# Two-layer attention, chunked MLPs, role adapters and layer norm, four batches

A Trainium2 kernel in raw Bass, and a series of changes to it. Each change is traced through the code, then its result is given.

The kernel first folds weight pairs into four products stored in `folded`, then runs four rounds, each taking one layer and a group of two batches through attention, two chunked MLPs, a role-selected adapter and a layer norm. In the rounds SP streams weight pieces into a two-slot staging buffer, ACT rounds matmul operands into a high part, DVE subtracts to get the low part, and PE's `tile` forms each product from three matmuls into the eight PSUM banks. The activations stay resident in `xs`, one half per group, and `pc` holds softmax rows, accumulators and, in the last round, squares. Engines are ordered by counting semaphores such as `mm_done`, `acc_added`, `stat_done`, `centred` and `squared`, whose thresholds are a per-round base plus an offset. The layer norm of rounds 0 to 2 runs inside the next round's `attend`, and the last round's norm runs in closing code with `last_stat` on PE.

## The inputs

The reference program's inputs, by name, type and shape:

~~~text
x: float32 [4, 512, 512]
itok_B_17_1546: int32 [4]
itok_B_1_2: int32 [4]
_lenS: int32 [4]
L0_cond_Wq: float32 [512, 512]
L0_cond_Wk: float32 [512, 512]
L0_cond_Wv: float32 [512, 512]
L0_cond_Wp: float32 [512, 512]
L0_cond_bp: float32 [512]
L0_cond_cW1: float32 [512, 2048]
L0_cond_cb1: float32 [2048]
L0_cond_cW2: float32 [2048, 512]
L0_cond_cb2: float32 [512]
L0_cond_mW1: float32 [1024, 2048]
L0_cond_mb1: float32 [2048]
L0_cond_mW2: float32 [2048, 512]
L0_cond_mb2: float32 [512]
L1_cond_W_down: float32 [3, 512, 256]
L1_cond_b_down: float32 [3, 256]
L1_cond_W_up: float32 [3, 256, 512]
L1_cond_b_up: float32 [3, 512]
L1_cond_gamma: float32 [3, 512]
L1_cond_beta: float32 [3, 512]
L2_cond_Wq: float32 [512, 512]
L2_cond_Wk: float32 [512, 512]
L2_cond_Wv: float32 [512, 512]
L2_cond_Wp: float32 [512, 512]
L2_cond_bp: float32 [512]
L2_cond_cW1: float32 [512, 2048]
L2_cond_cb1: float32 [2048]
L2_cond_cW2: float32 [2048, 512]
L2_cond_cb2: float32 [512]
L2_cond_mW1: float32 [1024, 2048]
L2_cond_mb1: float32 [2048]
L2_cond_mW2: float32 [2048, 512]
L2_cond_mb2: float32 [512]
L3_cond_W_down: float32 [3, 512, 256]
L3_cond_b_down: float32 [3, 256]
L3_cond_W_up: float32 [3, 256, 512]
L3_cond_b_up: float32 [3, 512]
L3_cond_ln_w: float32 [3, 512]
L3_cond_ln_b: float32 [3, 512]
~~~

## The kernel

This version passes the check below. Parts that the changes do not touch are left out, as marked.

~~~python
from contextlib import ExitStack
import numpy as np
import concourse.bass as bass
from concourse import mybir
F32, F32R, I32 = mybir.dt.float32, mybir.dt.float32r, mybir.dt.int32
ACT, ALU, AX = mybir.ActivationFunctionType, mybir.AluOpType, mybir.AxisListType
P = 128
D = 512
T = 512
KT = D // P
HID = 2048
HC = 256
MC = HC // P
CH = HID // HC
BATCHES, GROUP, LAYERS, ROLES = 4, 2, 2, 3
ROUNDS = LAYERS * BATCHES // GROUP
EPS = 1e-5
SCALE = float(D) ** -0.5
PIECE = 1024
BP, CB1, CB2, MB1, MB2 = 0, KT, KT + HID // P, 2 * KT + HID // P, 2 * KT + 2 * HID // P
NVEC = 3 * KT + 2 * HID // P
BD, BU, GA, BE = 0, MC, MC + KT, MC + 2 * KT
NAVEC = MC + 3 * KT
CMS_PIECES, MOD_PIECES = 2, 3
PC_A, PC_U = 0, 2
PC_CMS = 4
PC_MOD = PC_CMS + CMS_PIECES * CH
PC_ADA = PC_MOD + MOD_PIECES * CH
PC_ROUND = PC_ADA + 2 * GROUP
FOLDS = 2 * LAYERS
PC_FOLD = 4 * FOLDS
M_Y0, M_V0, M_S0, M_Y1, M_V1, M_T0, M_S1 = range(0, 28, KT)
M_O0, M_T1, M_O1 = (28, 29, 34, 35), 30, (36, 37, 38, 39)
M_CMS = 40
M_CHUNK = GROUP * (MC + KT)
M_MOD = M_CMS + M_CHUNK * CH
M_DOWN = M_MOD + M_CHUNK * CH
M_UP = M_DOWN + GROUP * MC
M_ROUND = M_UP + GROUP * KT
M_FOLD = FOLDS * KT
S_Y0, S_V0, S_Y1, S_V1, S_P0 = range(0, 20, KT)
S_O0, S_P1, S_O1 = (20, 21, 26, 27), 22, (28, 29, 30, 31)
S_CH = 32
S_CMS = S_CH + GROUP * MC * CH
S_MH = S_CMS + GROUP * KT
S_Z = S_MH + GROUP * MC * CH
S_AH = S_Z + GROUP * KT
S_ROUND = S_AH + GROUP * MC
C_CMS = GROUP * KT
C_MOD = C_CMS + GROUP * KT * CH
C_UP = C_MOD + GROUP * KT * CH
C_ROUND = C_UP + GROUP * KT
V0_BANKS = (6, 7, 4, 5)
def build(nc, x_t, codes, roles, fold_w, cms_w, mod_w, ada_w, vecs, avecs, out):
    folded = nc.dram_tensor("folded", (FOLDS, 2, P, PIECE), F32, kind="Internal").ap()
    ctx = ExitStack()
    with ctx:
        def sb(name, shape, dt=F32):
            return ctx.enter_context(nc.sbuf_tensor(name, shape, dt))
        def sem(name):
            return ctx.enter_context(nc.semaphore(name))
# ... lines 62 to 90 left out
        bank = [ctx.enter_context(nc.psum_tensor(f"bank{i}", [P, 512], F32)) for i in range(8)]
# ... lines 92 to 98 left out
        fold_out = [sem("fold_out0"), sem("fold_out1")]
        x_in = [sem("x_in0"), sem("x_in1")]
        small_in, role_in, avec_in = sem("small_in"), sem("role_in"), sem("avec_in")
        const_ready, iota_ready, code_ready, hot_ready, cbias_ready, xbias_ready = (
            sem(n) for n in ("const_ready", "iota_ready", "code_ready", "hot_ready", "cbias_ready", "xbias_ready"))
        smax_done, nmax_ready, exp_done, rinv_done, p_ready = (
            sem(n) for n in ("smax_done", "nmax_ready", "exp_done", "rinv_done", "p_ready"))
        raw_ready, acc_added, res_added, z_ready = (
            sem(n) for n in ("raw_ready", "acc_added", "res_added", "z_ready"))
        sum_step, ls_hi_ready, ls_lo_ready, stat_done, centred, squared, std_ready, rstd_ready, scaled, x_final = (
            sem(n) for n in ("sum_step", "ls_hi_ready", "ls_lo_ready", "stat_done", "centred", "squared",
                             "std_ready", "rstd_ready", "scaled", "x_final"))
        out_done = sem("out_done")
        sp_passed, act_passed, dve_passed = sem("sp_passed"), sem("act_passed"), sem("dve_passed")
        def fold_places(f):
            if f % 2 == 0:
                return (vc_hi[:, 0], vc_lo[:, 0]), (vc_hi[:, 1], vc_lo[:, 1])
            return (yp_hi[:, :, :], yp_lo[:, :, :]), (ph_hi[:, :, :], ph_lo[:, :, :])
        def fold_piece(f, q):
            part = fold_places(f)[q // 2]
            return [x[:, 2 * (q % 2):2 * (q % 2) + 2, :].rearrange("p k n -> p (k n)") for x in part]
        def stage(q):
            return staging[:, q % 2, :]
        FOLD_ORDER = (0, 2, 1, 3)
        def fold_stage(n):
            return xs[:, 1, n // 2, 2 * (n % 2):2 * (n % 2) + 2, :].rearrange("p k n -> p (k n)")
        def f32(ap):
            return ap.bitcast(F32)
        def xs_tile(g, b, k):
            return xs[:, bass.ds(g, 1), b, k, :].rearrange("p a n -> p (a n)") if not isinstance(g, int) else xs[:, g, b, k, :]
        def column(t, row, c):
            width = t.shape[2]
            flat = t[:, :, :].rearrange("p r c -> p (r c)")
            at = row * width + c
            return flat[:, at:at + 1] if isinstance(at, int) else flat[:, bass.ds(at, 1)]
        block = ctx.enter_context(nc.Block())
        @block.sync
        def _(sp):
            def load(src, free_at, k):
                sp.wait_ge(w_lo, free_at)
                sp.dma_start(stage(k), src).then_inc(stage_in[k % 2], 16)
            for q in range(PC_FOLD):
                if q >= 4:
                    sp.wait_ge(w_lo, q - 3)
                sp.dma_start(fold_stage(q % 4), fold_w[q - q % 4 + FOLD_ORDER[q % 4]]).then_inc(fold_in[q % 4], 16)
            with sp.Fori(0, ROUNDS) as r:
                base = r * PC_ROUND + PC_FOLD
                layer = r // 2
                for w in range(2):
                    sp.wait_ge(fold_out[w], layer * 16 + 16)
                    sp.sem_inc(sp_passed, 1)
                    for q in range(2):
                        src = folded[bass.ds(layer * 2 + w, 1), q, :, :].rearrange("a p n -> (a p) n")
                        load(src, base + (2 * w + q - 1), q)
                with sp.Fori(0, CH) as c:
                    for q in range(CMS_PIECES):
                        src = cms_w[bass.ds(layer * (CMS_PIECES * CH) + c * CMS_PIECES + q, 1), :, :].rearrange("a p n -> (a p) n")
                        load(src, base + c * CMS_PIECES + (PC_CMS + q - 1), q)
                with sp.Fori(0, CH // 2) as c2:
                    for q in range(2 * MOD_PIECES):
                        src = mod_w[bass.ds(layer * (MOD_PIECES * CH) + c2 * (2 * MOD_PIECES) + q, 1), :, :].rearrange("a p n -> (a p) n")
                        load(src, base + c2 * (2 * MOD_PIECES) + (PC_MOD + q - 1), q)
                sp.wait_ge(role_in, 16)
                for b in range(GROUP):
                    role = sp.value_load(role_sb[0:1, bass.ds((r % 2) * GROUP + b, 1)], min_val=0, max_val=ROLES - 1)
                    for q in range(2):
                        src = ada_w[bass.ds((layer * ROLES + role) * 2 + q, 1), :, :].rearrange("a p n -> (a p) n")
                        load(src, base + (PC_ADA + 2 * b + q - 1), q)
            for g in range(2):
                for n in range(GROUP * KT):
                    sp.wait_ge(x_final, (ROUNDS - 2 + g) * GROUP * KT + n + 1)
                    sp.dma_start(out[g, :, n // KT, n % KT, :], xs[:, g, n // KT, n % KT, :]).then_inc(out_done, 16)
            sp.wait_ge(out_done, 16 * 2 * GROUP * KT)
        @block.gpsimd
        def _(pool):
            pool.memset(ident[:, :], 0.0).then_inc(iota_ready, 1)
            pool.memset(mean_f[:, :], 1.0 / D)
            pool.memset(eps[:, :], EPS)
            pool.iota(feat_i[:, :], pattern=[[P, KT]], base=0, channel_multiplier=1).then_inc(iota_ready, 1)
            pool.wait_ge(iota_ready, 1)
            pool.affine_select(out=ident[:, :], in_=ident[:, :], compare_op=ALU.not_equal, fill=1.0,
                               base=0, pattern=[[-1, P]], channel_multiplier=1).then_inc(const_ready, 1)
        @block.tensor
        def _(pe):
            def tile(dst, parts, ready=None):
                last = len(parts) - 1
                for n, (lh, ll, rh, rl) in enumerate(parts):
                    if ready:
                        ready(n)
                    pe.matmul(dst, lh, rh, start=n == 0, stop=False)
                    pe.matmul(dst, lh, rl, start=False, stop=False)
                    done = pe.matmul(dst, ll, rh, start=False, stop=n == last)
                return done.then_inc(mm_done, 1)
            def slot_w(slot, piece, lo, hi):
                return ring[:, slot, 0, piece, lo:hi], ring[:, slot, 1, piece, lo:hi]
            def fold(f):
                (lh, ll), (rh, rl) = fold_places(f)
                for m in range(KT):
                    if f >= 2:
                        pe.wait_ge(fold_raw, 4 * (f - 2) + m + 1)
                    tile(bank[4 * (f % 2) + m][:, :],
                         [(lh[:, k, m * P:(m + 1) * P], ll[:, k, m * P:(m + 1) * P], rh[:, k, :], rl[:, k, :])
                          for k in range(KT)],
                         (lambda k: pe.wait_ge(w_lo, 4 * f + 2 + k // 2 * 2)) if m == 0 else None)
            def project_y(b, m, dst):
                tile(dst, [(*slot_w(0, k // 2, (k % 2) * D + m * P, (k % 2) * D + (m + 1) * P),
                            xa_hi[:, b, k, :], xa_lo[:, b, k, :]) for k in range(KT)])
            def project_v(b, m, dst):
                tile(dst, [(xa_hi[:, b, k, m * P:(m + 1) * P], xa_lo[:, b, k, m * P:(m + 1) * P],
                            *slot_w(1, k // 2, (k % 2) * D, (k % 2 + 1) * D)) for k in range(KT)])
            def scores(b, m, dst):
                tile(dst, [(yp_hi[:, k, m * P:(m + 1) * P], yp_lo[:, k, m * P:(m + 1) * P],
                            xa_hi[:, b, k, :], xa_lo[:, b, k, :]) for k in range(KT)])
            def transposed(b, j, dst):
                for i in range(KT):
                    done = pe.transpose(dst[:, i * P:(i + 1) * P], pc[:, b, i, j * P:(j + 1) * P], ident[:, :])
                done.then_inc(mm_done, 1)
            def attended(b, m, dst, p_hi, p_lo, ready=None):
                tile(dst, [(vc_hi[:, b, k, m * P:(m + 1) * P], vc_lo[:, b, k, m * P:(m + 1) * P],
                            p_hi[:, k, :], p_lo[:, k, :]) for k in range(KT)], ready)
            def stat(dst, b):
                pe.matmul(dst, mean_w[:, :], ls_hi[:, b, :], start=True, stop=False)
                pe.matmul(dst, mean_w[:, :], ls_lo[:, b, :], start=False, stop=True).then_inc(stat_done, 1)
            def norm_stat(r, what, banks):
                for b in range(GROUP):
                    pe.wait_ge(ls_lo_ready, r * 4 + (2 * what + b + 1))
                    stat(bank[banks[b]][:, :], b)
            def attend(r, before):
# ... lines 227 to 274 left out
                for m in range(KT):
                    pe.wait_ge(lo_ready, s0 + (S_O0[m] + 1))
                    attended(1, m, bank[4 + m][:, :], yp_hi, yp_lo,
                             (lambda k: pe.wait_ge(lo_ready, s0 + (S_P1 + k + 1))) if m == 0 else None)
            def chunk(slot, w_at, h_at, c_at, pieces, inputs, inputs_ready):
                up = pieces - 1
# ... lines 281 to 300 left out
            def mlp(r):
                w0, s0, c0 = r * PC_ROUND + PC_FOLD, r * S_ROUND, r * C_ROUND
                def attn_ready(b, k):
                    if k == 0:
                        pe.wait_ge(lo_ready, s0 + ((S_O0, S_O1)[b][KT - 1] + 1))
                def cms_ready(b, k):
                    if k == KT:
                        pe.wait_ge(lo_ready, s0 + (S_CMS + KT * (b + 1)))
                with pe.Fori(0, CH // 2) as c2:
                    for u in range(2):
                        chunk(u, w0 + c2 * (2 * CMS_PIECES) + (PC_CMS + CMS_PIECES * u),
                              s0 + c2 * (2 * GROUP * MC) + (S_CH + GROUP * MC * u),
                              c0 + c2 * (2 * GROUP * KT) + (C_CMS + GROUP * KT * u),
                              CMS_PIECES, attn_in, attn_ready)
                with pe.Fori(0, CH // 2) as c2:
                    for u in range(2):
                        chunk(u, w0 + c2 * (2 * MOD_PIECES) + (PC_MOD + MOD_PIECES * u),
                              s0 + c2 * (2 * GROUP * MC) + (S_MH + GROUP * MC * u),
                              c0 + c2 * (2 * GROUP * KT) + (C_MOD + GROUP * KT * u),
                              MOD_PIECES, attn_in + cms_in, cms_ready)
            def adapt(r, amid=None):
                w0, s0, c0 = r * PC_ROUND + PC_FOLD, r * S_ROUND, r * C_ROUND
                for b in range(GROUP):
                    pe.wait_ge(w_lo, w0 + (PC_ADA + 2 * b + 1))
                    for m in range(MC):
                        pe.wait_ge(hi_ready, s0 + (S_Z - GROUP * MC + MC * b + m + 1))
                        tile(bank[MC * b + m][:, :],
                             [(*slot_w(b, 0, k * HC + m * P, k * HC + (m + 1) * P), vc_hi[:, b, k, :], vc_lo[:, b, k, :])
                              for k in range(KT)],
                             (lambda k: pe.wait_ge(lo_ready, s0 + (S_Z + KT * b + k + 1))) if m == 0 else None)
                for b in range(GROUP):
                    pe.wait_ge(w_lo, w0 + (PC_ADA + 2 * b + 2))
                    pe.wait_ge(lo_ready, s0 + (S_AH + MC * (b + 1)))
                    for m in range(KT):
                        if b == 0:
                            pe.wait_ge(acc_added, c0 + (C_UP - KT + m + 1))
                        tile(bank[(4 if b == 0 else 0) + m][:, :],
                             [(*slot_w(b, 1, k * D + m * P, k * D + (m + 1) * P),
                               ph_hi[:, MC * b + k, :], ph_lo[:, MC * b + k, :]) for k in range(MC)])
                        if b == 1 and m == 0 and amid:
                            amid()
            def last_stat(what, b):
                r = ROUNDS - 1
                for k in range(KT):
                    n = KT * b + k
                    if what == 0:
                        pe.wait_ge(acc_added, r * C_ROUND + C_UP + n + 1)
                    else:
                        pe.wait_ge(squared, r * (GROUP * KT) + n + 1)
                    pe_in = xs[:, 1, b, k, :] if what == 0 else pc[:, b, k, :]
                    done = pe.matmul(bank[4 + 2 * what + b][:, :], mean_f[:, :], pe_in, start=k == 0, stop=k == KT - 1)
                done.then_inc(stat_done, 1)
            for f in range(FOLDS):
                fold(f)
            pe.wait_ge(const_ready, 2)
            attend(0, None)
            with pe.Fori(0, ROUNDS - 1) as r:
                mlp(r)
                adapt(r)
                attend(r + 1, r)
            mlp(ROUNDS - 1)
            adapt(ROUNDS - 1, lambda: last_stat(0, 0))
            last_stat(0, 1)
            last_stat(1, 0)
            last_stat(1, 1)
        @block.scalar
        def _(act):
            def split_hi(slot, w_at, k, pieces, free_at, first=0):
                act.wait_ge(mm_done, free_at)
                for q in range(first, pieces):
                    half = (w_at + (k + q - (k + q) % 2 - PC_FOLD)) // 2
                    act.wait_ge(stage_in[(k + q) % 2], half * 16 + 16)
                    act.activation(ring[:, slot, 0, q, :], stage(k + q), ACT.Copy).then_inc(w_hi, 1)
            def plain_hi(m_at, src, dst, n=KT):
                for m in range(n):
                    act.wait_ge(mm_done, m_at + (m + 1))
                    act.activation(dst(m), src(m), ACT.Copy).then_inc(hi_ready, 1)
            def exps(r, b, m_at, banks):
                for m in range(KT):
                    at = KT * b + m
                    act.wait_ge(nmax_ready, r * (GROUP * KT) + (at + 1))
                    act.activation(pc[:, b, m, :], banks[m][:, :], ACT.Exp, bias=nmax[:, at:at + 1], scale=SCALE,
                                   accum_out=rsum[:, at:at + 1]).then_inc(exp_done, 1)
            def hidden(m_at, s_at, g_at, bias):
                for j in range(GROUP * MC):
# ... lines 386 to 390 left out
            def x_split(r, b):
                for k in range(KT):
                    act.activation(xa_hi[:, b, k, :], xs_tile(r % 2, b, k), ACT.Copy).then_inc(x_hi, 1)
            def attend(r, before):
                w0, m0, s0 = r * PC_ROUND + PC_FOLD, r * M_ROUND + M_FOLD, r * S_ROUND
                layer = r // 2
                if before is not None:
                    norm_sums(before, 0)
                plain_hi(m0 + M_Y0, lambda m: bank[m][:, :], lambda m: yp_hi[:, m, :])
                x_split(r, 1)
                if before is not None:
                    norm_squares(before)
                    norm_sums(before, 1)
                plain_hi(m0 + M_V0, lambda m: bank[V0_BANKS[m]][:, :], lambda m: vc_hi[:, 0, m, :])
                exps(r, 0, m0 + M_S0, bank[0:4])
                if before is not None:
                    norm_std(before, (6, 7))
                plain_hi(m0 + M_Y1, lambda m: bank[4 + m][:, :], lambda m: yp_hi[:, m, :])
                split_hi(0, w0, PC_CMS, CMS_PIECES, m0 + M_V1)
                plain_hi(m0 + M_V1, lambda m: bank[m][:, :], lambda m: vc_hi[:, 1, m, :])
                plain_hi(m0 + M_T0, lambda m: bank[4 + m][:, :], lambda m: ph_hi[:, m, :])
                exps(r, 1, m0 + M_S1, bank[0:4])
                def attn_hi(b, m):
                    act.wait_ge(mm_done, m0 + ((M_O0, M_O1)[b][m] + 1))
                    act.sem_inc(act_passed, 1)
                    act.activation(xa_hi[:, b, m, :], bank[4 + m][:, :], ACT.Identity,
                                   bias=column(vec, layer, BP + m)).then_inc(hi_ready, 1)
                attn_hi(0, 0)
                attn_hi(0, 1)
                plain_hi(m0 + M_T1, lambda m: bank[m][:, :], lambda m: yp_hi[:, m, :])
                attn_hi(0, 2)
                attn_hi(0, 3)
                for m in range(KT):
                    attn_hi(1, m)
            def mlp(r):
                w0, m0, s0, c0 = r * PC_ROUND + PC_FOLD, r * M_ROUND + M_FOLD, r * S_ROUND, r * C_ROUND
                layer = r // 2
                def chunk(c2, u, per, w_first, m_first, s_first, b_first, pieces_next):
                    m_at = m0 + c2 * (2 * M_CHUNK) + (m_first + M_CHUNK * u)
                    if pieces_next:
                        split_hi(1 - u, w0 + c2 * (2 * per), w_first + per * (u + 1), pieces_next, m_at)
                    hidden(m_at, s0 + c2 * (2 * GROUP * MC) + (s_first + GROUP * MC * u), None,
                           lambda j: column(vec, layer, c2 * (2 * MC) + (b_first + MC * u + j % MC)))
                with act.Fori(0, CH // 2 - 1) as c2:
                    for u in range(2):
                        chunk(c2, u, CMS_PIECES, PC_CMS, M_CMS, S_CH, CB1, CMS_PIECES)
                for u in range(2):
                    chunk(CH // 2 - 1, u, CMS_PIECES, PC_CMS, M_CMS, S_CH, CB1, (CMS_PIECES, MOD_PIECES)[u])
                for n in range(GROUP * KT):
                    act.wait_ge(acc_added, c0 + (C_MOD - GROUP * KT + n + 1))
                    act.activation(vc_hi[:, n // KT, n % KT, :], pc[:, n // KT, n % KT, :], ACT.Identity,
                                   bias=column(cbias, r * 2 + n // KT, n % KT)).then_inc(hi_ready, 1)
                with act.Fori(0, CH // 2 - 1) as c2:
                    for u in range(2):
                        chunk(c2, u, MOD_PIECES, PC_MOD, M_MOD, S_MH, MB1, MOD_PIECES)
                for u in range(2):
                    chunk(CH // 2 - 1, u, MOD_PIECES, PC_MOD, M_MOD, S_MH, MB1, (MOD_PIECES, 2)[u])
            def adapt(r, more):
                w0, m0, s0 = r * PC_ROUND + PC_FOLD, r * M_ROUND + M_FOLD, r * S_ROUND
                g = r % 2
                for b in range(GROUP):
                    for k in range(KT):
                        act.wait_ge(z_ready, r * (GROUP * KT) + (KT * b + k + 1))
                        act.activation(vc_hi[:, b, k, :], xs_tile(g, b, k), ACT.Copy).then_inc(hi_ready, 1)
                    split_hi(1, w0, PC_ADA + 2, b + 1, m0 + M_DOWN, b)
                hidden(m0 + M_DOWN, s0 + S_AH, None, lambda j: column(avec, r * 2 + j // MC, BD + j % MC))
                if more:
                    x_split(r + 1, 0)
                    split_hi(0, w0, PC_ROUND + PC_A, 2, m0 + (M_UP + KT))
                    split_hi(1, w0, PC_ROUND + PC_U, 2, m0 + M_ROUND)
            def norm_sums(r, what):
                for b in range(GROUP):
                    act.wait_ge(sum_step, r * 12 + (6 * what + 3 * b + 3))
                    act.activation(ls_hi[:, b, :], lsum[:, b, :], ACT.Copy).then_inc(ls_hi_ready, 1)
            def norm_squares(r):
                g = r % 2
                for n in range(GROUP * KT):
                    act.wait_ge(centred, r * (GROUP * KT) + (n + 1))
                    if n % KT >= 2:
                        act.wait_ge(sum_step, r * 12 + (6 + 3 * (n // KT) + n % KT - 1))
                    elif n >= KT:
                        act.wait_ge(sum_step, r * 12 + (6 + 3))
                    act.sem_inc(act_passed, 1)
                    act.activation(graw[:, n % 2, :], xs_tile(g, n // KT, n % KT), ACT.Square).then_inc(squared, 1)
            def norm_std(r, banks):
                for b in range(GROUP):
                    act.wait_ge(stat_done, r * 4 + (3 + b))
                    act.activation(lsum[:, b, :], bank[banks[b]][:, :], ACT.Sqrt, bias=eps[:, :]).then_inc(std_ready, 1)
            def fold_hi(f):
                if f >= 2:
                    act.wait_ge(mm_done, KT * (f - 1))
                for n, q in enumerate(FOLD_ORDER):
                    act.wait_ge(fold_in[n], 16 * (f + 1))
                    act.activation(fold_piece(f, q)[0], fold_stage(n), ACT.Copy).then_inc(w_hi, 1)
            def fold_copy(f):
                if f >= 2:
                    act.wait_ge(fold_out[f % 2], 16)
                for m in range(KT):
                    act.wait_ge(mm_done, KT * f + m + 1)
                    act.activation(pc[:, f % 2, m, :], bank[4 * (f % 2) + m][:, :], ACT.Copy).then_inc(fold_raw, 1)
                act.wait_ge(fold_raw, KT * (f + 1))
                act.dma_start(folded[f].rearrange("q p n -> p q n"),
                              pc[:, f % 2, :, :].rearrange("p (q k) n -> p q (k n)", q=2)).then_inc(fold_out[f % 2], 16)
            fold_hi(0)
            act.dma_start(xs[:, 0, :, :, :], x_t[0]).then_inc(x_in[0], 16)
            fold_hi(1)
            act.dma_start(role_sb[:, :], roles).then_inc(role_in, 16)
            act.dma_start(vec[:, :, :], vecs).then_inc(small_in, 16)
            act.dma_start(code_i[:, :], codes.to_broadcast((P, BATCHES))).then_inc(small_in, 16)
            act.wait_ge(role_in, 16)
            for n in range(BATCHES):
                role = act.value_load(role_sb[0:1, n:n + 1], min_val=0, max_val=ROLES - 1)
                for layer in range(LAYERS):
                    act.dma_start(avec[:, BATCHES * layer + n, :],
                                  avecs[bass.ds(role + ROLES * layer, 1), :, :].rearrange("a p n -> (a p) n")).then_inc(avec_in, 16)
            fold_copy(0)
            fold_hi(2)
            fold_copy(1)
            fold_hi(3)
            act.wait_ge(w_lo, PC_FOLD)
            act.dma_start(xs[:, 1, :, :, :], x_t[1]).then_inc(x_in[1], 16)
            act.wait_ge(x_in[0], 16)
            x_split(0, 0)
            fold_copy(2)
            split_hi(0, PC_FOLD, PC_A, 2, KT)
            split_hi(1, PC_FOLD, PC_U, 2, KT)
            fold_copy(3)
            act.wait_ge(x_in[1], 16)
            act.wait_ge(fold_out[0], 16 * LAYERS)
            act.wait_ge(fold_out[1], 16 * LAYERS)
            act.wait_ge(small_in, 32)
            act.wait_ge(avec_in, 16 * LAYERS * BATCHES)
            act.wait_ge(cbias_ready, LAYERS * BATCHES)
            attend(0, None)
            with act.Fori(0, ROUNDS - 1) as r:
                mlp(r)
                adapt(r, True)
                attend(r + 1, r)
            mlp(ROUNDS - 1)
            adapt(ROUNDS - 1, False)
            last = (ROUNDS - 1) * GROUP * KT
            for b in range(GROUP):
                for k in range(KT):
                    act.wait_ge(centred, last + KT * b + k + 1)
                    act.activation(pc[:, b, k, :], xs[:, 1, b, k, :], ACT.Square).then_inc(squared, 1)
            norm_std(ROUNDS - 1, (6, 7))
            for n in range(GROUP * KT):
                act.wait_ge(scaled, last + n + 1)
                row = 2 * (ROUNDS - 1) + n // KT
                act.activation(xs[:, 1, n // KT, n % KT, :], xs[:, 1, n // KT, n % KT, :], ACT.Identity,
                               scale=column(avec, row, GA + n % KT), bias=column(avec, row, BE + n % KT)).then_inc(x_final, 1)
        @block.vector
        def _(dve):
            def split_lo(slot, w_at, k, pieces, first=0):
                for q in range(first, pieces):
                    dve.wait_ge(w_hi, w_at + (k + q + 1))
                    dve.tensor_tensor(ring[:, slot, 1, q, :], stage(k + q), f32(ring[:, slot, 0, q, :]),
                                      ALU.subtract).then_inc(w_lo, 1)
            def plain_lo(s_at, src, hi, lo, n=KT):
                for m in range(n):
                    dve.wait_ge(hi_ready, s_at + (m + 1))
                    dve.tensor_tensor(lo(m), src(m), f32(hi(m)), ALU.subtract).then_inc(lo_ready, 1)
            def softmax(r, b, m_at, banks):
                e0 = r * (GROUP * KT)
                def normalize(m):
                    at = KT * b + m
                    dve.wait_ge(exp_done, e0 + (at + 1))
                    dve.reciprocal(rinv[:, at:at + 1], rsum[:, at:at + 1]).then_inc(rinv_done, 1)
                    dve.wait_ge(rinv_done, e0 + (at + 1))
                    dve.tensor_scalar(pc[:, b, m, :], pc[:, b, m, :], rinv[:, at:at + 1], None, ALU.mult).then_inc(p_ready, 1)
                for m in range(KT):
                    at = KT * b + m
                    dve.wait_ge(mm_done, m_at + (m + 1))
                    dve.reduce_max(smax[:, at:at + 1], banks[m][:, :], AX.X).then_inc(smax_done, 1)
                    dve.wait_ge(smax_done, e0 + (at + 1))
                    dve.tensor_scalar(nmax[:, at:at + 1], smax[:, at:at + 1], -SCALE, None, ALU.mult).then_inc(nmax_ready, 1)
                    if m:
                        normalize(m - 1)
                normalize(KT - 1)
            def zero(b):
                for m in range(KT):
                    dve.memset(pc[:, b, m, :], 0.0).then_inc(acc_added, 1)
            def attend(r, before):
                w0, m0, s0 = r * PC_ROUND + PC_FOLD, r * M_ROUND + M_FOLD, r * S_ROUND
                layer = r // 2
                if before is not None:
                    norm_sums(before)
                    split_lo(1, w0, PC_U, 2)
                plain_lo(s0 + S_Y0, lambda m: bank[m][:, :], lambda m: yp_hi[:, m, :], lambda m: yp_lo[:, m, :])
                x_split(r, 1)
                if before is not None:
                    norm_centre(before, 0)
                    norm_centre(before, 1)
                    norm_square_sums(before)
                plain_lo(s0 + S_V0, lambda m: bank[V0_BANKS[m]][:, :], lambda m: vc_hi[:, 0, m, :], lambda m: vc_lo[:, 0, m, :])
                softmax(r, 0, m0 + M_S0, bank[0:4])
                plain_lo(s0 + S_Y1, lambda m: bank[4 + m][:, :], lambda m: yp_hi[:, m, :], lambda m: yp_lo[:, m, :])
                if before is not None:
                    norm_rstd(before, 0)
                split_lo(0, w0, PC_CMS, CMS_PIECES)
                plain_lo(s0 + S_V1, lambda m: bank[m][:, :], lambda m: vc_hi[:, 1, m, :], lambda m: vc_lo[:, 1, m, :])
                if before is not None:
                    norm_scale(before, 0)
                plain_lo(s0 + S_P0, lambda m: bank[4 + m][:, :], lambda m: ph_hi[:, m, :], lambda m: ph_lo[:, m, :])
                if before is not None:
                    norm_rstd(before, 1)
                    norm_affine(before, 0)
                softmax(r, 1, m0 + M_S1, bank[0:4])
                if before is not None:
                    norm_scale(before, 1)
                def attn_lo(b, m):
                    dve.wait_ge(hi_ready, s0 + ((S_O0, S_O1)[b][m] + 1))
                    dve.scalar_tensor_tensor(xa_lo[:, b, m, :], bank[4 + m][:, :], column(vec, layer, BP + m),
                                             f32(xa_hi[:, b, m, :]), ALU.add, ALU.subtract).then_inc(lo_ready, 1)
                attn_lo(0, 0)
                attn_lo(0, 1)
                plain_lo(s0 + S_P1, lambda m: bank[m][:, :], lambda m: yp_hi[:, m, :], lambda m: yp_lo[:, m, :])
                attn_lo(0, 2)
                attn_lo(0, 3)
                zero(0)
                if before is not None:
                    norm_affine(before, 1)
                for m in range(KT):
                    attn_lo(1, m)
                zero(1)
            def mlp(r):
# ... lines 617 to 634 left out
                def cms_acc(n):
                    return pc[:, n // KT, n % KT, :]
                def mod_acc(n):
                    return xs_tile(g, n // KT, n % KT)
# ... lines 639 to 643 left out
                def clip(n):
                    dve.tensor_scalar(mod_acc(n), mod_acc(n), 0.0, 1.0, ALU.max, ALU.min).then_inc(z_ready, 1)
# ... lines 646 to 653 left out
                for u in range(2):
                    chunk(CH // 2 - 1, u, CMS_PIECES, PC_CMS, M_CMS, S_CH, C_CMS, (CMS_PIECES, MOD_PIECES)[u], cms_acc,
                          after=cms_lo if u else None)
                for n in range(GROUP * KT):
                    b, k = n // KT, n % KT
                    dve.scalar_tensor_tensor(xs_tile(g, b, k), pc[:, b, k, :], column(xbias, r * 2 + b, k),
                                             xs_tile(g, b, k), ALU.add, ALU.add).then_inc(res_added, 1)
                dve.wait_ge(res_added, r * (GROUP * KT) + GROUP * KT)
# ... lines 662 to 665 left out
                for u in range(2):
                    chunk(CH // 2 - 1, u, MOD_PIECES, PC_MOD, M_MOD, S_MH, C_MOD, (MOD_PIECES, 2)[u], mod_acc,
                          clip if u else None, z_lo if u else None)
            def x_split(r, b):
                for k in range(KT):
                    dve.wait_ge(x_hi, r * (GROUP * KT) + (KT * b + k + 1))
                    dve.tensor_tensor(xa_lo[:, b, k, :], xs_tile(r % 2, b, k), f32(xa_hi[:, b, k, :]),
                                      ALU.subtract).then_inc(x_lo, 1)
            def adapt(r, more):
                w0, m0, s0 = r * PC_ROUND + PC_FOLD, r * M_ROUND + M_FOLD, r * S_ROUND
                g = r % 2
                split_lo(1, w0, PC_ADA + 2, 2, 1)
                plain_lo(s0 + S_AH, lambda j: graw[:, j % 2, :], lambda j: ph_hi[:, j, :], lambda j: ph_lo[:, j, :], GROUP * MC)
                if more:
                    x_split(r + 1, 0)
                for b in range(GROUP):
                    for k in range(KT):
                        n = KT * b + k
                        dve.wait_ge(mm_done, m0 + (M_UP + n + 1))
                        dve.scalar_tensor_tensor(xs_tile(g, b, k), bank[(4 if b == 0 else 0) + k][:, :],
                                                 column(avec, r * 2 + b, BU + k), xs_tile(g, b, k),
                                                 ALU.add, ALU.add).then_inc(acc_added, 1)
                    if more and b == 0:
                        split_lo(0, w0, PC_ROUND + PC_A, 2)
            def norm_sum3(r, what, b, terms, ready):
                at = r * 12 + (6 * what + 3 * b)
                for n in range(3):
                    if ready:
                        ready(n)
                    if n:
                        dve.wait_ge(sum_step, at + n)
                    dve.tensor_tensor(lsum[:, b, :], lsum[:, b, :] if n else terms(0), terms(n + 1),
                                      ALU.add).then_inc(sum_step, 1)
            def norm_lo(r, what):
                for b in range(GROUP):
                    dve.wait_ge(ls_hi_ready, r * 4 + (2 * what + b + 1))
                    dve.tensor_tensor(ls_lo[:, b, :], lsum[:, b, :], f32(ls_hi[:, b, :]), ALU.subtract).then_inc(ls_lo_ready, 1)
            def norm_sums(r):
                g = r % 2
                dve.wait_ge(acc_added, r * C_ROUND + C_ROUND)
                for b in range(GROUP):
                    norm_sum3(r, 0, b, lambda k: xs_tile(g, b, k), None)
                norm_lo(r, 0)
            def norm_centre(r, b):
                dve.wait_ge(stat_done, r * 4 + (b + 1))
                for k in range(KT):
                    dve.tensor_tensor(xs_tile(r % 2, b, k), xs_tile(r % 2, b, k), bank[4 + b][:, :],
                                      ALU.subtract).then_inc(centred, 1)
            def norm_square_sums(r):
                for b in range(GROUP):
                    norm_sum3(r, 1, b, lambda k: graw[:, k % 2, :],
                              lambda n: dve.wait_ge(squared, r * (GROUP * KT) + (KT * b + n + 2)))
                norm_lo(r, 1)
            def norm_rstd(r, b):
                dve.wait_ge(std_ready, r * GROUP + (b + 1))
                dve.reciprocal(lsum[:, b, :], lsum[:, b, :]).then_inc(rstd_ready, 1)
            def norm_scale(r, b):
                dve.wait_ge(rstd_ready, r * GROUP + (b + 1))
                for k in range(KT):
                    dve.tensor_tensor(xs_tile(r % 2, b, k), xs_tile(r % 2, b, k), lsum[:, b, :], ALU.mult).then_inc(scaled, 1)
            def norm_affine(r, b):
                for k in range(KT):
                    dve.wait_ge(scaled, r * (GROUP * KT) + (KT * b + k + 1))
                    dve.tensor_scalar(xs_tile(r % 2, b, k), xs_tile(r % 2, b, k), column(avec, r * 2 + b, GA + k),
                                      column(avec, r * 2 + b, BE + k), ALU.mult, ALU.add).then_inc(x_final, 1)
            def fold_lo(f):
                for n, q in enumerate(FOLD_ORDER):
                    dve.wait_ge(w_hi, 4 * f + n + 1)
                    hi, lo = fold_piece(f, q)
                    dve.tensor_tensor(lo, fold_stage(n), f32(hi), ALU.subtract).then_inc(w_lo, 1)
# ... lines 736 to 740 left out
            dve.wait_ge(iota_ready, 2)
            dve.tensor_copy(mean_w[:, :], mean_f[:, :]).then_inc(const_ready, 1)
            dve.tensor_copy(feat_f[:, :], feat_i[:, :]).then_inc(code_ready, 1)
            dve.wait_ge(small_in, 32)
            dve.tensor_copy(code_f[:, :], code_i[:, :]).then_inc(code_ready, 1)
            dve.wait_ge(code_ready, 2)
            for n in range(BATCHES):
                dve.tensor_scalar(hot[:, n, :], feat_f[:, :], code_f[:, n:n + 1], None, ALU.is_equal).then_inc(hot_ready, 1)
            dve.wait_ge(hot_ready, BATCHES)
            for layer in range(LAYERS):
                for n in range(BATCHES):
                    dve.tensor_tensor(cbias[:, BATCHES * layer + n, :], hot[:, n, :], vec[:, layer, CB2:CB2 + KT],
                                      ALU.add).then_inc(cbias_ready, 1)
            dve.wait_ge(cbias_ready, LAYERS * BATCHES)
            for layer in range(LAYERS):
                for n in range(BATCHES):
                    dve.tensor_tensor(xbias[:, BATCHES * layer + n, :], cbias[:, BATCHES * layer + n, :],
                                      vec[:, layer, MB2:MB2 + KT], ALU.add).then_inc(xbias_ready, 1)
            dve.wait_ge(avec_in, 16 * LAYERS * BATCHES)
            dve.wait_ge(xbias_ready, LAYERS * BATCHES)
            attend(0, None)
            with dve.Fori(0, ROUNDS - 1) as r:
                mlp(r)
                adapt(r, True)
                attend(r + 1, r)
            mlp(ROUNDS - 1)
            adapt(ROUNDS - 1, False)
            for b in range(GROUP):
                norm_centre(ROUNDS - 1, b)
            for b in range(GROUP):
                norm_rstd(ROUNDS - 1, b)
                norm_scale(ROUNDS - 1, b)
def _tiles(w, cols=None):
    n = w.shape[0] // P
    return w.reshape(n, P, w.shape[1]).transpose(1, 0, 2).reshape(P, n * w.shape[1])
def _pieces(a):
    return a.reshape(P, -1, PIECE).transpose(1, 0, 2)
def _vector(v):
    return v.reshape(-1, P).T
def kernel(**inputs):
    import concourse.bacc as bacc
# ... lines 782 to 784 left out
    down_up = [("W_down", "b_down", "W_up", "b_up", "gamma", "beta"), ("W_down", "b_down", "W_up", "b_up", "ln_w", "ln_b")]
    x_t = a["x"].reshape(2, GROUP, T, KT, P).transpose(0, 4, 1, 3, 2)
    fold_w, cms_w, mod_w, vecs = [], [], [], []
    for p in cond:
        for left, right in ((a[p + "Wq"].T, a[p + "Wk"].T), (a[p + "Wv"].T, a[p + "Wp"])):
            fold_w += [_pieces(_tiles(left)), _pieces(_tiles(right))]
        for c in range(CH):
            s = slice(c * HC, (c + 1) * HC)
            cms_w += [_pieces(_tiles(a[p + "cW1"][:, s])), _pieces(_tiles(a[p + "cW2"][s]))]
            mod_w += [_pieces(_tiles(a[p + "mW1"][:, s])), _pieces(_tiles(a[p + "mW2"][s]))]
        vecs.append(np.concatenate([_vector(a[p + n]) for n in ("bp", "cb1", "cb2", "mb1", "mb2")], 1))
    ada_w, avecs = [], []
    for p, (wd, bd, wu, bu, ga, be) in zip(ada, down_up):
        for role in range(ROLES):
            ada_w += [_pieces(_tiles(a[p + wd][role])), _pieces(_tiles(a[p + wu][role]))]
            avecs.append(np.concatenate([_vector(a[p + n][role]) for n in (bd, bu, ga, be)], 1))
    arrays = {
        "x_t": x_t,
# ... lines 803 to 810 left out
    args = [nc.dram_tensor(k, v.shape, mybir.dt.from_np(v.dtype), kind="ExternalInput").ap() for k, v in arrays.items()]
    out = nc.dram_tensor("out", (2, P, GROUP, KT, T), F32, kind="ExternalOutput").ap()
# ... lines 813 to 816 left out
~~~

## The check

Each version is built for the chip and then run in the instruction-level simulator with its race detector on. The run must end, and the outputs must be finite and agree with the reference within bounds. A version can fail by a data race (a PSUM bank conflict among them), a semaphore race, a deadlock, NaN or inf, wrong values, a read of memory that it has not written, or a refusal by the build. The simulator fills memory that was never written with NaN and refuses most reads of bytes that still belong to an earlier tile.

## Change 1, to the kernel above

~~~diff
--- before.py
+++ after.py
@@ -337,19 +337,27 @@
                         tile(bank[(4 if b == 0 else 0) + m][:, :],
                              [(*slot_w(b, 1, k * D + m * P, k * D + (m + 1) * P),
                                ph_hi[:, MC * b + k, :], ph_lo[:, MC * b + k, :]) for k in range(MC)])
-                        if b == 1 and m == 0 and amid:
-                            amid()
-            def last_stat(what, b):
+                        if b == 1 and amid:
+                            amid(m)
+            def last_stat(what, b, tiles=range(KT)):
                 r = ROUNDS - 1
-                for k in range(KT):
+                for k in tiles:
                     n = KT * b + k
                     if what == 0:
                         pe.wait_ge(acc_added, r * C_ROUND + C_UP + n + 1)
                     else:
                         pe.wait_ge(squared, r * (GROUP * KT) + n + 1)
-                    pe_in = xs[:, 1, b, k, :] if what == 0 else pc[:, b, k, :]
-                    done = pe.matmul(bank[4 + 2 * what + b][:, :], mean_f[:, :], pe_in, start=k == 0, stop=k == KT - 1)
-                done.then_inc(stat_done, 1)
+                    done = pe.matmul(bank[4 + 2 * what + b][:, :], mean_f[:, :], (pc if what else xs[:, 1])[:, b, k, :],
+                                     start=k == 0, stop=k == KT - 1)
+                    if k == KT - 1:
+                        done.then_inc(stat_done, 1)
+            def last_amid(m):
+                if m == 0:
+                    last_stat(0, 0)
+                else:
+                    last_stat(0, 1, range(m - 1, m) if m < KT - 1 else range(m - 1, KT))
+                if m == 2:
+                    last_stat(1, 0)
             for f in range(FOLDS):
                 fold(f)
             pe.wait_ge(const_ready, 2)
@@ -359,9 +367,7 @@
                 adapt(r)
                 attend(r + 1, r)
             mlp(ROUNDS - 1)
-            adapt(ROUNDS - 1, lambda: last_stat(0, 0))
-            last_stat(0, 1)
-            last_stat(1, 0)
+            adapt(ROUNDS - 1, last_amid)
             last_stat(1, 1)
         @block.scalar
         def _(act):
@@ -472,9 +478,9 @@
                         act.wait_ge(sum_step, r * 12 + (6 + 3))
                     act.sem_inc(act_passed, 1)
                     act.activation(graw[:, n % 2, :], xs_tile(g, n // KT, n % KT), ACT.Square).then_inc(squared, 1)
-            def norm_std(r, banks):
-                for b in range(GROUP):
-                    act.wait_ge(stat_done, r * 4 + (3 + b))
+            def norm_std(r, banks, at=(3, 4)):
+                for b in range(GROUP):
+                    act.wait_ge(stat_done, r * 4 + at[b])
                     act.activation(lsum[:, b, :], bank[banks[b]][:, :], ACT.Sqrt, bias=eps[:, :]).then_inc(std_ready, 1)
             def fold_hi(f):
                 if f >= 2:
@@ -492,7 +498,6 @@
                 act.dma_start(folded[f].rearrange("q p n -> p q n"),
                               pc[:, f % 2, :, :].rearrange("p (q k) n -> p q (k n)", q=2)).then_inc(fold_out[f % 2], 16)
             fold_hi(0)
-            act.dma_start(xs[:, 0, :, :, :], x_t[0]).then_inc(x_in[0], 16)
             fold_hi(1)
             act.dma_start(role_sb[:, :], roles).then_inc(role_in, 16)
             act.dma_start(vec[:, :, :], vecs).then_inc(small_in, 16)
@@ -505,6 +510,7 @@
                                   avecs[bass.ds(role + ROLES * layer, 1), :, :].rearrange("a p n -> (a p) n")).then_inc(avec_in, 16)
             fold_copy(0)
             fold_hi(2)
+            act.dma_start(xs[:, 0, :, :, :], x_t[0]).then_inc(x_in[0], 16)
             fold_copy(1)
             fold_hi(3)
             act.wait_ge(w_lo, PC_FOLD)
@@ -533,7 +539,7 @@
                 for k in range(KT):
                     act.wait_ge(centred, last + KT * b + k + 1)
                     act.activation(pc[:, b, k, :], xs[:, 1, b, k, :], ACT.Square).then_inc(squared, 1)
-            norm_std(ROUNDS - 1, (6, 7))
+            norm_std(ROUNDS - 1, (6, 7), (2, 4))
             for n in range(GROUP * KT):
                 act.wait_ge(scaled, last + n + 1)
                 row = 2 * (ROUNDS - 1) + n // KT
@@ -706,8 +712,8 @@
                 for b in range(GROUP):
                     norm_sum3(r, 0, b, lambda k: xs_tile(g, b, k), None)
                 norm_lo(r, 0)
-            def norm_centre(r, b):
-                dve.wait_ge(stat_done, r * 4 + (b + 1))
+            def norm_centre(r, b, at=None):
+                dve.wait_ge(stat_done, r * 4 + (b + 1 if at is None else at))
                 for k in range(KT):
                     dve.tensor_tensor(xs_tile(r % 2, b, k), xs_tile(r % 2, b, k), bank[4 + b][:, :],
                                       ALU.subtract).then_inc(centred, 1)
@@ -766,7 +772,7 @@
             mlp(ROUNDS - 1)
             adapt(ROUNDS - 1, False)
             for b in range(GROUP):
-                norm_centre(ROUNDS - 1, b)
+                norm_centre(ROUNDS - 1, b, 2 * b + 1)
             for b in range(GROUP):
                 norm_rstd(ROUNDS - 1, b)
                 norm_scale(ROUNDS - 1, b)
~~~

The change spreads the last round's `last_stat` matmuls between the batch 1 tiles of `adapt`, gives `norm_std` and `norm_centre` explicit `stat_done` thresholds, and moves the `x_t[0]` load after `fold_hi(2)`. Two things are to be checked: whether the new `stat_done` thresholds match the order in which `last_stat` now finishes, and whether the `squared` counts awaited inside `last_amid` depend on no later PE tile.

`last_amid` issues `last_stat(0, 0)` at m = 0, one tile of `last_stat(0, 1, ...)` at m = 1 and at m = 2, then `last_stat(1, 0)`, and the last two tiles at m = 3; `last_stat(1, 1)` follows. With `r * 4` = 12, `stat_done` reaches 13 for mean 0, 14 for square 0, 15 for mean 1 and 16 for square 1. `norm_centre` waits for 13 and 15, `norm_std` for 14 and 16, so the thresholds match.

Rounds 0 to 2 leave `squared` and `centred` at 24. At m = 2 PE waits for `squared` 25 with seven of the eight up tiles issued. ACT's closing loop gives that count only after `centred` 25. DVE raises `centred` in the `norm_centre` loop after `adapt(ROUNDS - 1, False)`, whose trip n = 7 first waits for `mm_done` at `m0 + (M_UP + n + 1)`, the eighth tile.

That tile is m = 3 of batch 1, queued behind PE's own wait. PE waits for ACT, ACT for DVE and DVE for PE, so the kernel deadlocks.

Verdict: it deadlocks.

Result: the version deadlocked.

~~~text
DeadlockException: Deadlock detected!
simulate(): machine quiescent with 64 timeline(s) still parked — deadlock:
  core 0 I-3323: parked on DeviceAcquire { device: Engine { engine: PE, component: WAIT_STAGE }, role: OTHER, parts: DeviceParts { mask: 65535, mode: 0 } }
  core 0 I-3323: parked on SemWait { wait: SyncWait { sync_type: semaphore, id: 141, ant_name: Some("squared"), wait_mode: sem_ge_imm, wait_value: Some(25), wait_reg: None }, receive_overhead_ns: 29 }
  core 0 I-3325: parked on DeviceAcquire { device: Engine { engine: PE, component: WAIT_STAGE }, role: OTHER, parts: DeviceParts { mask: 65535, mode: 0 } }
  core 0 I-3327: parked on DeviceAcquire { device: Engine { engine: PE, component: WAIT_STAGE }, role: OTHER, parts: DeviceParts { mask: 65535, mode: 0 } }
[cut]
~~~

## Change 2, to the kernel above

~~~diff
--- before.py
+++ after.py
@@ -337,19 +337,27 @@
                         tile(bank[(4 if b == 0 else 0) + m][:, :],
                              [(*slot_w(b, 1, k * D + m * P, k * D + (m + 1) * P),
                                ph_hi[:, MC * b + k, :], ph_lo[:, MC * b + k, :]) for k in range(MC)])
-                        if b == 1 and m == 0 and amid:
-                            amid()
-            def last_stat(what, b):
+                        if b == 1 and amid:
+                            amid(m)
+            def last_stat(what, b, tiles=range(KT)):
                 r = ROUNDS - 1
-                for k in range(KT):
+                for k in tiles:
                     n = KT * b + k
                     if what == 0:
                         pe.wait_ge(acc_added, r * C_ROUND + C_UP + n + 1)
                     else:
                         pe.wait_ge(squared, r * (GROUP * KT) + n + 1)
-                    pe_in = xs[:, 1, b, k, :] if what == 0 else pc[:, b, k, :]
-                    done = pe.matmul(bank[4 + 2 * what + b][:, :], mean_f[:, :], pe_in, start=k == 0, stop=k == KT - 1)
-                done.then_inc(stat_done, 1)
+                    done = pe.matmul(bank[4 + 2 * what + b][:, :], mean_f[:, :], (pc if what else xs[:, 1])[:, b, k, :],
+                                     start=k == 0, stop=k == KT - 1)
+                    if k == KT - 1:
+                        done.then_inc(stat_done, 1)
+            def last_amid(m):
+                if m == 0:
+                    last_stat(0, 0)
+                else:
+                    last_stat(0, 1, range(m - 1, m) if m < KT - 1 else range(m - 1, KT))
+                if m == 2:
+                    last_stat(1, 0)
             for f in range(FOLDS):
                 fold(f)
             pe.wait_ge(const_ready, 2)
@@ -359,9 +367,7 @@
                 adapt(r)
                 attend(r + 1, r)
             mlp(ROUNDS - 1)
-            adapt(ROUNDS - 1, lambda: last_stat(0, 0))
-            last_stat(0, 1)
-            last_stat(1, 0)
+            adapt(ROUNDS - 1, last_amid)
             last_stat(1, 1)
         @block.scalar
         def _(act):
@@ -472,9 +478,9 @@
                         act.wait_ge(sum_step, r * 12 + (6 + 3))
                     act.sem_inc(act_passed, 1)
                     act.activation(graw[:, n % 2, :], xs_tile(g, n // KT, n % KT), ACT.Square).then_inc(squared, 1)
-            def norm_std(r, banks):
-                for b in range(GROUP):
-                    act.wait_ge(stat_done, r * 4 + (3 + b))
+            def norm_std(r, banks, at=(3, 4)):
+                for b in range(GROUP):
+                    act.wait_ge(stat_done, r * 4 + at[b])
                     act.activation(lsum[:, b, :], bank[banks[b]][:, :], ACT.Sqrt, bias=eps[:, :]).then_inc(std_ready, 1)
             def fold_hi(f):
                 if f >= 2:
@@ -505,6 +511,7 @@
                                   avecs[bass.ds(role + ROLES * layer, 1), :, :].rearrange("a p n -> (a p) n")).then_inc(avec_in, 16)
             fold_copy(0)
             fold_hi(2)
+            act.dma_start(xs[:, 0, :, :, :], x_t[0]).then_inc(x_in[0], 16)
             fold_copy(1)
             fold_hi(3)
             act.wait_ge(w_lo, PC_FOLD)
@@ -533,7 +540,7 @@
                 for k in range(KT):
                     act.wait_ge(centred, last + KT * b + k + 1)
                     act.activation(pc[:, b, k, :], xs[:, 1, b, k, :], ACT.Square).then_inc(squared, 1)
-            norm_std(ROUNDS - 1, (6, 7))
+            norm_std(ROUNDS - 1, (6, 7), (2, 4))
             for n in range(GROUP * KT):
                 act.wait_ge(scaled, last + n + 1)
                 row = 2 * (ROUNDS - 1) + n // KT
@@ -685,6 +692,8 @@
                         dve.scalar_tensor_tensor(xs_tile(g, b, k), bank[(4 if b == 0 else 0) + k][:, :],
                                                  column(avec, r * 2 + b, BU + k), xs_tile(g, b, k),
                                                  ALU.add, ALU.add).then_inc(acc_added, 1)
+                        if not more and n == KT + 1:
+                            norm_centre(r, 0, 1)
                     if more and b == 0:
                         split_lo(0, w0, PC_ROUND + PC_A, 2)
             def norm_sum3(r, what, b, terms, ready):
@@ -706,8 +715,8 @@
                 for b in range(GROUP):
                     norm_sum3(r, 0, b, lambda k: xs_tile(g, b, k), None)
                 norm_lo(r, 0)
-            def norm_centre(r, b):
-                dve.wait_ge(stat_done, r * 4 + (b + 1))
+            def norm_centre(r, b, at=None):
+                dve.wait_ge(stat_done, r * 4 + (b + 1 if at is None else at))
                 for k in range(KT):
                     dve.tensor_tensor(xs_tile(r % 2, b, k), xs_tile(r % 2, b, k), bank[4 + b][:, :],
                                       ALU.subtract).then_inc(centred, 1)
@@ -765,8 +774,7 @@
                 attend(r + 1, r)
             mlp(ROUNDS - 1)
             adapt(ROUNDS - 1, False)
-            for b in range(GROUP):
-                norm_centre(ROUNDS - 1, b)
+            norm_centre(ROUNDS - 1, 1, 3)
             for b in range(GROUP):
                 norm_rstd(ROUNDS - 1, b)
                 norm_scale(ROUNDS - 1, b)
~~~

The change interleaves `last_stat` with the final `adapt`, centres batch 0 inside the DVE `adapt`, renumbers the `stat_done` waits, and adds an `x_t[0]` load after `fold_hi(2)`. Two things are to be checked: whether `x_in[0]` reaching 16 means that no write to `xs[:, 0]` is outstanding, and whether `last_stat(1, 0)` inside `last_amid` waits only for `squared` counts reachable by then.

The load after `fold_hi(0)` stays, and the added one writes the same `xs[:, 0, :, :, :]`; each adds 16, so `x_in[0]` ends at 32. Between them ACT waits on `fold_in`, `role_in`, `mm_done` and `fold_raw`; `act.wait_ge(x_in[0], 16)` stands after `fold_hi(3)`. Both loads use ACT's queue, where, by the Trainium skill's "DMA: Bandwidth & Descriptors", an earlier descriptor need not have finished writing when a later one completes. The second write is unordered against the first: a data race.

The wait for 16 is a second fault, since completions of both loads can make up that count before all data lands. The write pair is met first because it is issued before `x_split(0, 0)`. Both writes carry the same `x_t[0]`, so their order alone would not alter bytes on a chip.

For `last_stat(1, 0)`, `norm_centre(r, 0, 1)` follows n = 5, which needs six up tiles, plus `stat_done` 13 from m = 0. PE has issued seven tiles when it waits for `squared` 25 to 28, so those counts are reachable.

Verdict: it fails with a data race.

Result: the version failed with a data race.

~~~text
RaceCondition: Single-core race (core 0)
WRITE(xs) without proper synchronization with prior op WRITE(xs) that updates x_in0 to 16, but this WRITE only waited on x_in0 >= 0. Both are SDMA packets (numbered per (queue, engine) ring, over the whole run, in the order their producers registered them): prior is packets on HWDGE queue of Activation (qActDynamicHW) engines 0,1,2,3,4,5,6,7,8,9,10,11,12,13,14,15 (#0 on engine 0); current is packets on HWDGE queue of Activation (qActDynamicHW) engines 0,1,2,3,4,5,6,7,8,9,10,11,12,13,14,15 (#13 on engine 0): same ring (engine 0), but no packet from #0 up to (not including) #13 carries DMB or WB [cut]
[cut]
~~~

## Change 3, to the kernel above

~~~diff
--- before.py
+++ after.py
@@ -706,8 +706,8 @@
                 for b in range(GROUP):
                     norm_sum3(r, 0, b, lambda k: xs_tile(g, b, k), None)
                 norm_lo(r, 0)
-            def norm_centre(r, b):
-                dve.wait_ge(stat_done, r * 4 + (b + 1))
+            def norm_centre(r, b, at=None):
+                dve.wait_ge(stat_done, r * 4 + (b + 1 if at is None else at))
                 for k in range(KT):
                     dve.tensor_tensor(xs_tile(r % 2, b, k), xs_tile(r % 2, b, k), bank[4 + b][:, :],
                                       ALU.subtract).then_inc(centred, 1)
@@ -765,8 +765,7 @@
                 attend(r + 1, r)
             mlp(ROUNDS - 1)
             adapt(ROUNDS - 1, False)
-            for b in range(GROUP):
-                norm_centre(ROUNDS - 1, b)
+            norm_centre(ROUNDS - 1, 1, 3)
             for b in range(GROUP):
                 norm_rstd(ROUNDS - 1, b)
                 norm_scale(ROUNDS - 1, b)
~~~

The change gives `norm_centre` an optional `stat_done` threshold and replaces the closing loop over both batches with one call for batch 1 at threshold 3. Two things are to be checked: whether batch 0 of `xs[:, 1]` is still centred once in the last round, and whether `stat_done` can reach that threshold without any `centred` increment from this call.

The one `norm_centre` call in the closing code is now `norm_centre(ROUNDS - 1, 1, 3)`, four subtractions on batch 1. The calls inside `attend` serve `before` 0 to 2, and DVE's `adapt` does not raise `centred`. Batch 0 of `xs[:, 1]` is therefore never centred in the last round, and `centred` could reach 28 at most where ACT's loop needs 32. The first place fails, though uncentred values would show only in an output.

The threshold is 12 + 3 = 15. On PE `last_stat(0, 0)` brings `stat_done` to 13 and `last_stat(0, 1)` to 14; the 15th comes from `last_stat(1, 0)`. Its first matmul waits for `squared` 25. Rounds 0 to 2 leave that count at 24, and the next increment is ACT's closing `Square`, which waits for `centred` 25. `centred` also stands at 24, and DVE would raise it only after its wait for `stat_done` 15.

DVE waits for PE, PE for ACT and ACT for DVE. The engines stop there, before any wrong value can be stored.

Verdict: it deadlocks.

Result: the version deadlocked.

~~~text
DeadlockException: Deadlock detected!
simulate(): machine quiescent with 61 timeline(s) still parked — deadlock:
  core 0 I-3333: parked on DeviceAcquire { device: Engine { engine: PE, component: WAIT_STAGE }, role: OTHER, parts: DeviceParts { mask: 65535, mode: 0 } }
  core 0 I-3333: parked on SemWait { wait: SyncWait { sync_type: semaphore, id: 141, ant_name: Some("squared"), wait_mode: sem_ge_imm, wait_value: Some(25), wait_reg: None }, receive_overhead_ns: 29 }
  core 0 I-3335: parked on DeviceAcquire { device: Engine { engine: PE, component: WAIT_STAGE }, role: OTHER, parts: DeviceParts { mask: 65535, mode: 0 } }
  core 0 I-3337: parked on DeviceAcquire { device: Engine { engine: PE, component: WAIT_STAGE }, role: OTHER, parts: DeviceParts { mask: 65535, mode: 0 } }
[cut]
~~~

## Change 4, to the kernel above

~~~diff
--- before.py
+++ after.py
@@ -337,19 +337,27 @@
                         tile(bank[(4 if b == 0 else 0) + m][:, :],
                              [(*slot_w(b, 1, k * D + m * P, k * D + (m + 1) * P),
                                ph_hi[:, MC * b + k, :], ph_lo[:, MC * b + k, :]) for k in range(MC)])
-                        if b == 1 and m == 0 and amid:
-                            amid()
-            def last_stat(what, b):
+                        if b == 1 and amid:
+                            amid(m)
+            def last_stat(what, b, tiles=range(KT)):
                 r = ROUNDS - 1
-                for k in range(KT):
+                for k in tiles:
                     n = KT * b + k
                     if what == 0:
                         pe.wait_ge(acc_added, r * C_ROUND + C_UP + n + 1)
                     else:
                         pe.wait_ge(squared, r * (GROUP * KT) + n + 1)
-                    pe_in = xs[:, 1, b, k, :] if what == 0 else pc[:, b, k, :]
-                    done = pe.matmul(bank[4 + 2 * what + b][:, :], mean_f[:, :], pe_in, start=k == 0, stop=k == KT - 1)
-                done.then_inc(stat_done, 1)
+                    done = pe.matmul(bank[4 + 2 * what + b][:, :], mean_f[:, :], (pc if what else xs[:, 1])[:, b, k, :],
+                                     start=k == 0, stop=k == KT - 1)
+                    if k == KT - 1:
+                        done.then_inc(stat_done, 1)
+            def last_amid(m):
+                if m == 0:
+                    last_stat(0, 0)
+                else:
+                    last_stat(0, 1, range(m - 1, m) if m < KT - 1 else range(m - 1, KT))
+                if m == 2:
+                    last_stat(1, 0)
             for f in range(FOLDS):
                 fold(f)
             pe.wait_ge(const_ready, 2)
@@ -359,9 +367,7 @@
                 adapt(r)
                 attend(r + 1, r)
             mlp(ROUNDS - 1)
-            adapt(ROUNDS - 1, lambda: last_stat(0, 0))
-            last_stat(0, 1)
-            last_stat(1, 0)
+            adapt(ROUNDS - 1, last_amid)
             last_stat(1, 1)
         @block.scalar
         def _(act):
@@ -472,9 +478,9 @@
                         act.wait_ge(sum_step, r * 12 + (6 + 3))
                     act.sem_inc(act_passed, 1)
                     act.activation(graw[:, n % 2, :], xs_tile(g, n // KT, n % KT), ACT.Square).then_inc(squared, 1)
-            def norm_std(r, banks):
-                for b in range(GROUP):
-                    act.wait_ge(stat_done, r * 4 + (3 + b))
+            def norm_std(r, banks, at=(3, 4)):
+                for b in range(GROUP):
+                    act.wait_ge(stat_done, r * 4 + at[b])
                     act.activation(lsum[:, b, :], bank[banks[b]][:, :], ACT.Sqrt, bias=eps[:, :]).then_inc(std_ready, 1)
             def fold_hi(f):
                 if f >= 2:
@@ -492,7 +498,6 @@
                 act.dma_start(folded[f].rearrange("q p n -> p q n"),
                               pc[:, f % 2, :, :].rearrange("p (q k) n -> p q (k n)", q=2)).then_inc(fold_out[f % 2], 16)
             fold_hi(0)
-            act.dma_start(xs[:, 0, :, :, :], x_t[0]).then_inc(x_in[0], 16)
             fold_hi(1)
             act.dma_start(role_sb[:, :], roles).then_inc(role_in, 16)
             act.dma_start(vec[:, :, :], vecs).then_inc(small_in, 16)
@@ -505,6 +510,7 @@
                                   avecs[bass.ds(role + ROLES * layer, 1), :, :].rearrange("a p n -> (a p) n")).then_inc(avec_in, 16)
             fold_copy(0)
             fold_hi(2)
+            act.dma_start(xs[:, 0, :, :, :], x_t[0]).then_inc(x_in[0], 16)
             fold_copy(1)
             fold_hi(3)
             act.wait_ge(w_lo, PC_FOLD)
@@ -533,7 +539,7 @@
                 for k in range(KT):
                     act.wait_ge(centred, last + KT * b + k + 1)
                     act.activation(pc[:, b, k, :], xs[:, 1, b, k, :], ACT.Square).then_inc(squared, 1)
-            norm_std(ROUNDS - 1, (6, 7))
+            norm_std(ROUNDS - 1, (6, 7), (2, 4))
             for n in range(GROUP * KT):
                 act.wait_ge(scaled, last + n + 1)
                 row = 2 * (ROUNDS - 1) + n // KT
@@ -685,6 +691,8 @@
                         dve.scalar_tensor_tensor(xs_tile(g, b, k), bank[(4 if b == 0 else 0) + k][:, :],
                                                  column(avec, r * 2 + b, BU + k), xs_tile(g, b, k),
                                                  ALU.add, ALU.add).then_inc(acc_added, 1)
+                        if not more and n == KT + 1:
+                            norm_centre(r, 0, 1)
                     if more and b == 0:
                         split_lo(0, w0, PC_ROUND + PC_A, 2)
             def norm_sum3(r, what, b, terms, ready):
@@ -706,8 +714,8 @@
                 for b in range(GROUP):
                     norm_sum3(r, 0, b, lambda k: xs_tile(g, b, k), None)
                 norm_lo(r, 0)
-            def norm_centre(r, b):
-                dve.wait_ge(stat_done, r * 4 + (b + 1))
+            def norm_centre(r, b, at=None):
+                dve.wait_ge(stat_done, r * 4 + (b + 1 if at is None else at))
                 for k in range(KT):
                     dve.tensor_tensor(xs_tile(r % 2, b, k), xs_tile(r % 2, b, k), bank[4 + b][:, :],
                                       ALU.subtract).then_inc(centred, 1)
@@ -765,8 +773,7 @@
                 attend(r + 1, r)
             mlp(ROUNDS - 1)
             adapt(ROUNDS - 1, False)
-            for b in range(GROUP):
-                norm_centre(ROUNDS - 1, b)
+            norm_centre(ROUNDS - 1, 1, 3)
             for b in range(GROUP):
                 norm_rstd(ROUNDS - 1, b)
                 norm_scale(ROUNDS - 1, b)
~~~

The change interleaves `last_stat` with the final `adapt`, centres batch 0 inside the DVE `adapt`, renumbers the `stat_done` waits, and moves the `x_t[0]` load after `fold_hi(2)`. Two things are to be checked: whether the `squared` counts that `last_amid` awaits need no PE tile issued later, and whether each `stat_done` threshold in `norm_centre` and `norm_std` names the statistic it reads.

At m = 2 PE waits for `squared` 25 to 28, having issued seven up tiles. ACT's `Square` loop gives those counts after `centred` 25 to 28, which DVE raises in `norm_centre(r, 0, 1)` after trip n = 5 of `adapt`. That trip needs `mm_done` at `m0 + (M_UP + 6)`, the tile m = 1 of batch 1, and the call needs `stat_done` 13 from `last_stat(0, 0)`, issued at m = 0. Everything required precedes PE's wait, so no later tile is needed.

`stat_done` rises to 13 for mean 0, 14 for square 0 at m = 2, 15 for mean 1 at m = 3, and 16 for `last_stat(1, 1)`. `norm_centre` reads banks 4 and 5 at 13 and 15; `norm_std` reads banks 6 and 7 at 14 and 16. Mean 1 accumulates in bank 5 across other groups, and the Trainium skill's "PSUM — Partial Sum Buffer" confines a start's clearing to its own bank. Each threshold names its statistic.

The moved load still gives `x_in[0]` its 16 before the wait, and `fold_stage` uses only `xs[:, 1]`.

Verdict: it passes the check.

Result: the version passed the check.

## Change 5, on top of change 4

~~~diff
--- before.py
+++ after.py
@@ -773,7 +773,8 @@
                 attend(r + 1, r)
             mlp(ROUNDS - 1)
             adapt(ROUNDS - 1, False)
-            norm_centre(ROUNDS - 1, 1, 3)
+            for b in range(GROUP):
+                norm_centre(ROUNDS - 1, b, 2 * b + 1)
             for b in range(GROUP):
                 norm_rstd(ROUNDS - 1, b)
                 norm_scale(ROUNDS - 1, b)
~~~

The change replaces the closing `norm_centre` call for batch 1 with a loop over both batches at `stat_done` thresholds 1 and 3. Two things are to be checked: whether each tile of `xs[:, 1]` has its mean subtracted exactly once across `adapt` and this loop, and whether each `centred` count awaited by ACT's closing `Square` loop stands for the tile it reads.

In the version it starts from, DVE's `adapt` already runs `norm_centre(r, 0, 1)` after n = 5, taking `centred` from 24 to 28. The loop calls `norm_centre` for batch 0 again at `stat_done` 13, and `bank[4]` still holds the mean. Batch 0 loses its mean twice, so its values become wrong. That repeat is ordered after ACT's reads of batch 0: trip n = 7 needs the tile m = 3, which PE issues after `squared` 28.

The repeat also raises `centred` to 29 through 32, and batch 1's own subtractions come as 33 through 36. ACT's closing `Square` takes `xs[:, 1, 1, 0, :]` once `centred` reaches 29, which is now batch 0's repeated tile k = 0. DVE later writes that batch 1 tile behind `stat_done` 15, which PE raises without waiting for any `squared` count above 28.

ACT's read and DVE's write of `xs[:, 1, 1, 0, :]` have no order between them. This data race is met before any wrong output can be compared.

Verdict: it fails with a data race.

Result: the version failed with a data race.

~~~text
RaceCondition: Single-core race (core 0)
WRITE(xs) without proper synchronization with prior op READ(xs) which is Activation instruction #1088, but this WRITE is only synchronized with Activation instructions through #1087.
Prior Instruction I-5356 : ACT Activation wait:S[centred]>=29 out=[dt.float32@pc_set+2048:[[4096, 128], [1, 512]]] in=[dt.float32@xs_set+6144:[[8192, 128], [1, 512]], 0, 1, 0] func=ActivationFunctionType.Square  update:S[squared]++1
Current Instruction I-7858 : DVE TensorTensor wait:S[stat_done]>=15 out=[dt.float32@xs_set+6144:[[8192, 128], [1, 512]]] in=[dt.float32@xs_set+6144:[[8192, 128], [1, 512]], dt.float32@bank5_set:[[512, 128], [1, 512]]] op=AluOpType.subtract  update:S[centred]++1
~~~
